# A change to a kernel

A Trainium2 kernel in raw Bass. Each change is traced through the code before it is run; then its result is given, and at the end why.

## The inputs

From the reference program:

~~~python
kernel_name = 'mk_sandwich_d1_jaxref_r8_60c4e7'
~~~

The reference program's inputs, by name, type and shape:

~~~text
L0_attn_x: float32 [2, 1024, 128]
L0_attn_Wq: float32 [128, 1024]
L0_attn_Wk: float32 [128, 1024]
L0_attn_Wv: float32 [128, 1024]
L0_attn_Wo: float32 [1024, 128]
L0_attn_bo: float32 [128]
L0_attn_rel_pos_bias: float32 [16, 128]
L0_ffn_Wfc_s: float32 [128, 512]
L0_ffn_bfc_s: float32 [512]
L0_ffn_Wproj_s: float32 [512, 128]
L0_ffn_bproj_s: float32 [128]
L0_ffn_Wr: float32 [128, 8]
L0_ffn_Wfc: float32 [8, 128, 512]
L0_ffn_bfc: float32 [8, 512]
L0_ffn_Wproj: float32 [8, 512, 128]
L0_ffn_bproj: float32 [8, 128]
~~~

## The kernel

This version passes the check below. Parts that the changes do not touch are left out, as marked.

~~~python
from contextlib import ExitStack
import concourse.bass as bass
from concourse import mybir
def transformer_block(
    nc: bass.Bass,
    x: bass.AP,
    Wq: bass.AP,
    Wk: bass.AP,
    Wv: bass.AP,
    Wo: bass.AP,
    bo: bass.AP,
    rel_pos_bias: bass.AP,
    Wfc_s: bass.AP,
    bfc_s: bass.AP,
    Wproj_s: bass.AP,
    bproj_s: bass.AP,
    Wr: bass.AP,
    Wfc: bass.AP,
    bfc: bass.AP,
    Wproj: bass.AP,
    bproj: bass.AP,
    out: bass.AP,
):
# ... lines 24 to 28 left out
    P = 128
    B, T, D = x.shape
    H, R = rel_pos_bias.shape
    HD = Wq.shape[1]
# ... lines 33 to 38 stand in the diff
    NC = QB // CH
    E = Wr.shape[1]
    NE = E + 1
    HID = Wfc_s.shape[1]
    HB = HID // P
    NCH = NB // CH
# ... lines 45 to 47 left out
    assert (P, D, R, DH, B, NC) == (128, 128, 128, 64, 2, 2)
# ... lines 49 to 52 left out
    G_UNIT = sum(GROUPS)
    G_HEAD = B * G_UNIT
    def group_of(s, g):
        return (s // QB) * G_UNIT + sum(GROUPS[: s % QB]) + g
# ... lines 57 to 63 stand in the diff
        for _c, _pv in enumerate((PV0, PV1)):
            for _s in sorted(set(_pv)):
                PV_SLOT[QB * _b + _s] = (_b, _c, _pv.index(_s), len(_pv) - _pv[::-1].index(_s))
            WO_SLOT[QB * _b + WO[_c]] = (_b, _c)
# ... lines 68 to 71 left out
             + [(n, c) for n in (1, 2) for c in range(NC, NCH)] + [(3, c) for c in range(NCH)])
    norms_to = lambda n, c: NORMS.index((n, c)) + 1
    SHARED_USE = sorted([(s, "qk", n, b, half) for s, (n, b, half) in QK_SLOT.items()]
                        + [(s % S, "wo", -(s // S), b, c) for s, (b, c) in WO_SLOT.items()])
# ... lines 76 to 81 stand in the diff
        def sb(name, shape, dt=f32):
            return ctx.enter_context(nc.sbuf_tensor(name, shape, dt))
        def pb(name, shape):
            return ctx.enter_context(nc.psum_tensor(name, shape, f32))
        def sem(name):
            return ctx.enter_context(nc.semaphore(name))
        x_sb = sb("x_sb", [P, NB, D])
        normed = sb("normed", [P, NB, D])
        acc = sb("acc", [P, NB, D])
        nT_hi = sb("nT_hi", [P, B * T], f32r)
        nT_lo = sb("nT_lo", [P, B * T], f32r)
        wqk = sb("wqk", [P, H, 2 * DH])
# ... lines 94 to 96 left out
        wo = sb("wo", [P, H, D])
        rel = sb("rel", [H, R])
        bias_line = sb("bias_line", [H, 3 * P])
        bias_all = sb("bias_all", [P, H, 2 * P])
        bias_b = [sb(f"bias_{b}", [P, 2 * P]) for b in range(B)]
        q_hl = [sb(f"q_hl{b}", [P, T], f32r) for b in range(B)]
        k_hl = [sb(f"k_hl{b}", [P, 2, T], f32r) for b in range(B)]
        v_raw = [sb(f"v_raw{b}", [P, QB, DH]) for b in range(B)]
        v_hl = [sb(f"v_hl{b}", [P, QB, 2 * DH], f32r) for b in range(B)]
        probs = [sb(f"probs{r}", [P, T]) for r in range(4)]
        pT_hi = [sb(f"pT_hi{c}", [P, CH * (c + 1), W], f32r) for c in range(NC)]
        pT_lo = [sb(f"pT_lo{c}", [P, CH * (c + 1), W], f32r) for c in range(NC)]
        oT = [sb(f"oT{c}", [P, W]) for c in range(NC)]
        head_out = [sb(f"head_out{c}", [P, W]) for c in range(NC)]
# ... lines 111 to 114 left out
        ident = sb("ident", [P, P])
        exchange = sb("exchange", [P, P])
        stats = sb("stats", [P, NB, 6])
        mv = sb("mv", [P, NB, 2])
        var_eps = sb("var_eps", [P, NB])
        std = sb("std", [P, NB])
        newton = sb("newton", [P, NB])
        rstd = sb("rstd", [P, NB])
        wv_hi = pT_hi[1][:, 0:2, :].rearrange("p a b -> p (a b)")
        wv_lo = pT_lo[1][:, 0:2, :].rearrange("p a b -> p (a b)")
# ... lines 125 to 146 stand in the diff
        out_ps = pb("out_ps", [P, W])
        shared_ps = pb("shared_ps", [P, W])
        banks = [score_ps[:, r * W:(r + 1) * W] for r in range(4)]
        def scores_of(i):
            return score_ps[:, i * W:(i + 1) * W] if i < CH else score_ps[:, (i % 2) * T:(i % 2 + 1) * T]
# ... lines 152 to 154 left out
        act_passed = sem("act_passed")
        dve_passed = sem("dve_passed")
        pool_passed = sem("pool_passed")
        x_loaded = [sem(f"x_loaded{c}") for c in range(NCH)]
        wqk_loaded = sem("wqk_loaded")
        wv_loaded = sem("wv_loaded")
# ... lines 161 to 167 stand in the diff
        bias_turned = sem("bias_turned")
        ident_ready = sem("ident_ready")
        pool_done = sem("pool_done")
# ... lines 171 to 210 left out
        moe_w_loaded = [sem(f"moe_w_loaded{i}") for i in range(2)]
# ... lines 212 to 214 left out
        logit_psum = sem("logit_psum")
        exp_ready = sem("exp_ready")
        logit_ready = sem("logit_ready")
# ... lines 218 to 231 stand in the diff
        x_blocks = x.rearrange("b (t p) d -> p (b t) d", p=P)
        out_blocks = out.rearrange("b (t p) d -> p (b t) d", p=P)
        @block.sync
        def _(sp):
            for c in range(NCH):
                sp.dma_start(x_sb[:, CH * c:CH * (c + 1), :],
                             x_blocks[:, CH * c:CH * (c + 1), :]).then_inc(x_loaded[c], 16)
            sp.wait_ge(dve_done, 2)
            sp.dma_start(bias_dram, bias_line[:]).then_inc(bias_line_stored, 16)
            sp.wait_ge(bias_line_stored, 16)
            sp.dma_start(bias_all[:], bass.AP(bias_dram.tensor, 0, [[1, P], [3 * P, H], [1, 2 * P]]))\
              .then_inc(bias_loaded, 16)
            for r in range(2):
                sp.dma_start(wo[r * DH:(r + 1) * DH, :, :],
                             Wo.rearrange("(h d) n -> d h n", h=H)).then_inc(wo_loaded, 16)
            def store_v(t):
                sp.wait_ge(v_evac_act, t + 1)
                sp.wait_ge(v_evac_dve, t + 1)
                sp.dma_start(v_dram[t * P:(t + 1) * P, :], probs[t % 4][:]).then_inc(v_stored[t % 4], 16)
            def load_v(h, b):
                src = bass.AP(v_dram.tensor, h * DH + b * T * HD, [[HD, P], [P * HD, QB], [1, DH]])
                sp.dma_start(v_raw[b][:], src).then_inc(v_loaded[b], 16)
            def place_qk(h, b):
                sp.wait_ge(qk_lo, h * (2 * B) + 2 * b + 2)
                for part in range(2):
                    sp.dma_start(q_hl[b][part * DH:(part + 1) * DH, :].bitcast(f32),
                                 k_hl[b][0:DH, part, :].bitcast(f32)).then_inc(q_copied[b], 16)
                sp.wait_ge(q_copied[b], h * 32 + 32)
                sp.dma_start(k_hl[b][0:DH, :, :].bitcast(f32), k_hl[b][DH:P, :, :].bitcast(f32))\
                  .then_inc(k_copied[b], 16)
            def head(h, last=False):
                if not (isinstance(h, int) and h == 0):
                    sp.wait_ge(v_ready, h * B)
                load_v(h, 1)
                place_qk(h, 1)
                if not last:
                    sp.wait_ge(v_ready, h * B + 1)
# ... lines 269 to 271 left out
            for t in range(NB):
                store_v(t)
            for r in range(4):
                sp.wait_ge(v_stored[r], 16 * (NB // 4))
            load_v(0, 0)
            head(0)
            with sp.Fori(1, H - 1) as h:
                head(h)
# ... lines 280 to 298 stand in the diff
                             normed[:, CH * c:CH * (c + 1), :]).then_inc(result_stored, 16)
            sp.wait_ge(result_stored, 16 * NCH)
        @block.gpsimd
        def _(pool):
            own = [0]
            def then_wait(ins):
                own[0] += 1
                ins.then_inc(pool_done, 1)
                pool.wait_ge(pool_done, own[0])
            then_wait(pool.memset(ident[:], 0.0))
            pool.affine_select(out=ident[:], in_=ident[:], compare_op=ALU.not_equal, fill=1.0, base=0,
                               pattern=[[-1, P]], channel_multiplier=1).then_inc(ident_ready, 1)
            then_wait(pool.memset(exchange[:], 0.0))
            pool.affine_select(out=exchange[:], in_=exchange[:], compare_op=ALU.not_equal, fill=1.0,
                               base=1 - P, pattern=[[1, P]], channel_multiplier=1).then_inc(ident_ready, 1)
            def split_wqk(h):
                pool.sem_inc(pool_passed, 1)
                pool.tensor_copy(wqk_hi[:], wqk[:, h, :]).then_inc(wqk_hi_done, 1)
                pool.wait_ge(wqk_hi_done, h + 1)
                pool.sem_inc(pool_passed, 1)
                pool.tensor_tensor(wqk_lo[:], wqk[:, h, :], wqk_hi[:], ALU.subtract).then_inc(wqk_ready, 1)
            def take_bias(h, b):
                pool.sem_inc(pool_passed, 1)
                pool.tensor_copy(bias_b[b][:], bias_all[:, h, :]).then_inc(bias_ready, 1)
            def zero_pads():
                for c in range(NC):
                    for part in (pT_hi, pT_lo):
                        zero = part[c][:, CH * c + CH - 1, (CH - 2) * P:(CH - 1) * P]
                        pool.tensor_scalar(zero, ident[:], 0.0, None, ALU.mult).then_inc(zeros_ready, 1)
            def split_v(h, b):
                n = h * B + b
                pool.wait_ge(v_loaded[b], h * 16 + 16)
                pool.sem_inc(pool_passed, 1)
                pool.tensor_copy(v_hl[b][:, :, 0:DH], v_raw[b][:]).then_inc(v_hi_done, 1)
                pool.wait_ge(v_hi_done, n + 1)
                pool.tensor_tensor(v_hl[b][:, :, DH:2 * DH], v_raw[b][:], v_hl[b][:, :, 0:DH],
                                   ALU.subtract).then_inc(v_ready, 1)
            def add_head(h, b, c):
                n = h * (B * NC) + b * NC + c
                pool.wait_ge(wo_scaled, n + 1)
                if not (isinstance(n, int) and n == 0):
                    pool.wait_ge(acc_added, n)
                blocks = slice(QB * b + CH * c, QB * b + CH * (c + 1))
                pool.tensor_tensor(acc[:, blocks, :], acc[:, blocks, :],
                                   head_out[c][:].rearrange("p (t d) -> p t d", d=D), ALU.add)\
# ... lines 344 to 368 left out
            split_wqk(0)
            pool.wait_ge(wv_hi_done, 1)
            pool.tensor_tensor(wv_lo, wv[:], wv_hi, ALU.subtract).then_inc(wv_split, 1)
# ... lines 372 to 386 stand in the diff
            split_v(0, 0)
            for s in range(S):
                slot(0, s, False, False)
            with pool.Fori(1, H - 1) as h:
                for s in range(S):
                    slot(h, s, True, False)
            for s in range(S):
# ... lines 394 to 404 stand in the diff
                if s in WO_SLOT:
                    if WO_SLOT[s] == (B - 1, NC - 1):
# ... lines 407 to 420 stand in the diff
            act.dma_start(wqk[:, :, 0:DH], Wq.rearrange("p (h d) -> p h d", h=H)).then_inc(wqk_loaded, 16)
            act.dma_start(wqk[:, :, DH:2 * DH], Wk.rearrange("p (h d) -> p h d", h=H)).then_inc(wqk_loaded, 16)
            act.dma_start(wv[:], Wv).then_inc(wv_loaded, 16)
# ... lines 424 to 427 left out
            def nT_evac(n, c):
                act.wait_ge(nT_psum, n * NCH + c + 1)
                act.activation(nT_hi[:, c * W:(c + 1) * W], trans_ps[c % 2][:], ACT.Copy)\
                   .then_inc(nT_hi_ready, 1)
            def split_qk_hi(h, b, half):
                act.wait_ge(qk_psum, h * (2 * B) + 2 * b + half + 1)
                if not (isinstance(h, int) and h == 0):
                    act.wait_ge(scores_ready, h * S + QB * b + QB - S)
                act.activation(k_hl[b][:, 0, half * W:(half + 1) * W], shared_ps[:], ACT.Copy).then_inc(qk_hi, 1)
# ... lines 437 to 439 left out
            act.activation(wqk[:, :, 0:DH], wqk[:, :, 0:DH], ACT.Copy, scale=SCALE).then_inc(wqk_scaled, 1)
# ... lines 441 to 443 left out
            act.activation(wv_hi, wv[:], ACT.Copy).then_inc(wv_hi_done, 1)
# ... lines 445 to 450 left out
            bias_flat = bias_all[:].rearrange("p h c -> p (h c)")
            for t in range(NB):
# ... lines 453 to 455 left out
                act.activation(probs[t % 4][:, 0:W], banks[(2 * t) % 4], ACT.Copy).then_inc(v_evac_act, 1)
                n = t - (NB - N_TURN)
                if n >= 0:
                    act.wait_ge(bias_turn_psum, n + 1)
                    act.activation(bias_flat[:, n * W:(n + 1) * W], trans_ps[n % 2][:], ACT.Copy)\
                       .then_inc(bias_turned, 1)
            for r in range(4):
                act.wait_ge(v_stored[r], 16 * (NB // 4))
            def exp(h, s):
                n = P * (s % QB + 1)
                act.wait_ge(min_ready, h * S + s + 1)
                act.activation(probs[s % 4][:, 0:n], scores_of(s % QB)[:, 0:n], ACT.Exp,
                               bias=row_min[:, s:s + 1], scale=-1.0,
                               accum_out=row_sum[:, s:s + 1]).then_inc(probs_ready, 1)
            def split_hi(h, s):
# ... lines 471 to 473 left out
                if q == 0 and not (isinstance(u, int) and u < NC):
                    act.wait_ge(oT_psum, u - (NC - 1))
                for g in range(GROUPS[i]):
# ... lines 477 to 479 left out
                    act.activation(pT_hi[c][:, CH * g:CH * g + m, q * P:(q + 1) * P],
                                   trans_ps[k % 2][:, 0:m * P].rearrange("p (m q) -> p m q", q=P),
                                   ACT.Copy).then_inc(pT_hi_ready, 1)
            def copy_oT(h, b, c, j0, j1):
# ... lines 484 to 486 left out
                act.activation(oT[c][:], out_ps[:], ACT.Copy).then_inc(oT_ready, 1)
            def slot(h, s, carried, last):
                if s >= LAG_ACT:
                    split_hi(h, s - LAG_ACT)
                elif carried:
# ... lines 492 to 503 left out
            with act.Fori(1, H - 1) as h:
# ... lines 505 to 517 left out
            root(2, 1)
            for c in range(NC):
                nT_evac(1, c)
# ... lines 521 to 550 stand in the diff
        def _(dve):
            own = [0]
            def then_wait(ins):
                own[0] += 1
                ins.then_inc(dve_done, 1)
                dve.wait_ge(dve_done, own[0])
            dve.memset(bias_line[:, 0:P], 0.0)
            then_wait(dve.memset(bias_line[:, 2 * P:3 * P], MASKED))
# ... lines 559 to 568 stand in the diff
                then_wait(last)
                dve.tensor_scalar(var_eps[:, lo:hi], mv[:, lo:hi, 1], EPS, None, ALU.add).then_inc(var_ready, 1)
            def inverse_std(n, c):
                lo, hi = CH * c, CH * (c + 1)
                r, v, t = rstd[:, lo:hi], var_eps[:, lo:hi], newton[:, lo:hi]
                dve.wait_ge(std_ready, norms_to(n, c))
                then_wait(dve.reciprocal(r, std[:, lo:hi]))
                then_wait(dve.tensor_tensor(t, r, r, ALU.mult))
# ... lines 577 to 585 stand in the diff
                dve.wait_ge(nT_hi_ready, n * NCH + c + 1)
                dve.tensor_tensor(nT_lo[:, c * W:(c + 1) * W], trans_ps[c % 2][:],
                                  nT_hi[:, c * W:(c + 1) * W], ALU.subtract).then_inc(nT_ready, 1)
            def split_qk_lo(h, b, half):
                cols = slice(half * W, (half + 1) * W)
                dve.wait_ge(qk_hi, h * (2 * B) + 2 * b + half + 1)
                dve.tensor_tensor(k_hl[b][:, 1, cols], shared_ps[:], k_hl[b][:, 0, cols],
                                  ALU.subtract).then_inc(qk_lo, 1)
            for c in range(NCH):
                dve.wait_ge(x_loaded[c], 16)
                moments(x_sb, c)
            for c in range(NCH):
                inverse_std(0, c)
                normalise(normed, x_sb, c).then_inc(normed_ready, 1)
# ... lines 600 to 604 left out
            for t in range(NB):
# ... lines 606 to 608 left out
                dve.tensor_copy(probs[t % 4][:, W:2 * W], banks[(2 * t + 1) % 4]).then_inc(v_evac_dve, 1)
            def row_minimum(h, s):
# ... lines 611 to 622 left out
                dve.sem_inc(dve_passed, 1)
                dve.tensor_tensor_reduce(out=ps[:, n - near:n], in0=ps[:, n - near:n],
                                         in1=bias_b[b][:, 2 * P - near:2 * P], scale=1.0, scalar=start,
                                         op0=ALU.add, op1=ALU.min,
                                         accum_out=row_min[:, s:s + 1]).then_inc(min_ready, 1)
            def split_lo(h, s):
                b, i = divmod(s, QB)
                c, q = divmod(i, CH)
                for g in range(GROUPS[i]):
                    k = group_of(s, g)
                    m = min(CH, i + 1 - CH * g)
                    dst = (slice(None), slice(CH * g, CH * g + m), slice(q * P, (q + 1) * P))
                    dve.wait_ge(pT_hi_ready, h * G_HEAD + k + 1)
                    dve.tensor_tensor(pT_lo[c][dst], trans_ps[k % 2][:, 0:m * P].rearrange("p (m q) -> p m q", q=P),
                                      pT_hi[c][dst], ALU.subtract).then_inc(pT_ready, 1)
# ... lines 638 to 643 left out
            def scale_head(h, b, c):
# ... lines 645 to 647 left out
                if not (isinstance(n, int) and n < NC):
                    dve.wait_ge(acc_added, n - (NC - 1))
                blocks = slice(QB * b + CH * c, QB * b + CH * (c + 1))
                dve.tensor_tensor(head_out[c][:].rearrange("p (t d) -> p t d", d=D),
                                  shared_ps[:].rearrange("p (t d) -> p t d", d=D),
                                  row_inv[:, blocks].unsqueeze(2).broadcast_to([P, CH, D]),
                                  ALU.mult).then_inc(wo_scaled, 1)
            def slot(h, s, carried, last):
# ... lines 656 to 658 left out
                elif carried:
# ... lines 660 to 671 left out
            with dve.Fori(1, H - 1) as h:
# ... lines 673 to 676 left out
            def norm_chunks(chunks):
                for c in chunks:
                    moments(acc, c)
                for c in chunks:
                    lo, hi = CH * c, CH * (c + 1)
                    inverse_std(1, c)
                    dve.tensor_tensor(shift[:, lo:hi], mv[:, lo:hi, 0], rstd[:, lo:hi], ALU.mult)
                    for t in range(lo, hi):
                        last = dve.scalar_tensor_tensor(out=x_sb[:, t, :], in0=acc[:, t, :],
                                                        scalar=rstd[:, t:t + 1], in1=x_sb[:, t, :],
                                                        op0=ALU.mult, op1=ALU.add)
                    then_wait(last)
                    moments(x_sb, c)
                for c in chunks:
                    inverse_std(2, c)
                    normalise(normed, x_sb, c).then_inc(normed_ready, 1)
# ... lines 693 to 701 left out
                    norm_chunks([0])
            norm_chunks([1])
            for c in range(NC):
# ... lines 705 to 738 stand in the diff
            dve.wait_ge(logit_psum, 1)
            lps = out_ps[:, 0:NB * E].rearrange("p (t e) -> p t e", e=E)
            each = lambda a: a.unsqueeze(2).broadcast_to([P, NB, E])
            then_wait(dve.tensor_reduce(top[0][:], lps, AX, ALU.max))
            dve.tensor_tensor(logit[:], lps, each(top[0][:]), ALU.subtract).then_inc(logit_ready, 1)
            dve.wait_ge(exp_ready, 1)
            prefer = order[:].unsqueeze(1).broadcast_to([P, NB, E])
            for i in range(2):
                then_wait(dve.tensor_reduce(top[i][:], rank[:], AX, ALU.max))
                then_wait(dve.tensor_tensor(pick[i][:], rank[:], each(top[i][:]), ALU.is_equal))
                then_wait(dve.tensor_tensor(pick[i][:], pick[i][:], prefer, ALU.mult))
                then_wait(dve.tensor_reduce(first[:], pick[i][:], AX, ALU.max))
                then_wait(dve.tensor_tensor(pick[i][:], pick[i][:], each(first[:]), ALU.is_equal))
                if i == 0:
                    then_wait(dve.scalar_tensor_tensor(
                        out=rank[:].rearrange("p t e -> p (t e)"), in0=pick[0][:].rearrange("p t e -> p (t e)"),
                        scalar=-2.0, in1=rank[:].rearrange("p t e -> p (t e)"), op0=ALU.mult, op1=ALU.add))
            then_wait(dve.tensor_tensor(first[:], top[0][:], top[1][:], ALU.add))
            then_wait(dve.reciprocal(first[:], first[:]))
# ... lines 758 to 788 stand in the diff
        def _(pe):
            def three(dst, w_hi, w_lo, m_hi, m_lo, start=True, stop=True):
                pe.matmul(dst, w_hi, m_hi, start=start, stop=False)
                pe.matmul(dst, w_hi, m_lo, start=False, stop=False)
                return pe.matmul(dst, w_lo, m_hi, start=False, stop=stop)
            def transposes(n, c):
# ... lines 795 to 797 left out
                for j in range(CH):
                    last = pe.transpose(trans_ps[c % 2][:, j * P:(j + 1) * P], normed[:, CH * c + j, :], ident[:])
                last.then_inc(nT_psum, 1)
            def project_qk(h, b, half):
                pe.wait_ge(wqk_ready, h + 1)
                cols = slice(b * T + half * W, b * T + (half + 1) * W)
                three(shared_ps[:], wqk_hi[:], wqk_lo[:], nT_hi[:, cols], nT_lo[:, cols]).then_inc(qk_psum, 1)
# ... lines 805 to 812 left out
            bias_flat = bias_all[:].rearrange("p h c -> p (h c)")
            pe.wait_ge(wv_split, 1)
            for t in range(NB):
                if t % CH == 0:
                    pe.wait_ge(nT_ready, t // CH + 1)
                for half in range(2):
                    if t >= 2:
                        pe.wait_ge(v_evac_act if half == 0 else v_evac_dve, t - 1)
                    cols, rows = slice(half * W, (half + 1) * W), slice(t * P, (t + 1) * P)
                    three(banks[(2 * t + half) % 4], nT_hi[:, rows], nT_lo[:, rows],
                          wv_hi[:, cols], wv_lo[:, cols]).then_inc(v_psum, 1)
                n = t - (NB - N_TURN)
                if n >= 0:
# ... lines 826 to 831 left out
                    pe.matmul(trans_ps[n % 2][:], exchange[:], bias_flat[:, n * W:(n + 1) * W],
                              start=True, stop=True).then_inc(bias_turn_psum, 1)
            def wait_shared(h, s, last):
                uses = [u for u in SHARED_USE if u[0] < s and not (isinstance(h, int) and h == 0 and u[2] < 0)
                        and not (last and u[2] > 0)]
                if isinstance(h, int) and h == 0 and not uses:
                    pe.wait_ge(qk_lo, NC)
                    return
                _, kind, n, b, part = uses[-1] if uses else SHARED_USE[-1]
                n = h + n if uses else h - 1
                if kind == "qk":
# ... lines 843 to 845 left out
            def scores(h, s):
# ... lines 847 to 849 left out
                if not (isinstance(h, int) and h == 0 and s < CH):
# ... lines 851 to 889 left out
            def project_out(h, b, c, j0, j1):
                if j0 == 0:
                    pe.wait_ge(oT_ready, h * (B * NC) + b * NC + c + 1)
                for j in range(j0, j1):
                    last = pe.matmul(shared_ps[:, j * P:(j + 1) * P], oT[c][:, j * P:(j + 1) * P],
# ... lines 895 to 897 left out
            def fillers(h, s, last):
                first = isinstance(h, int) and h == 0
                pieces = []
                for n, at in ((h - 1, s + S), (h, s)):
                    if at >= S and first:
# ... lines 903 to 926 left out
            for r in range(2):
                pe.wait_ge((v_evac_act, v_evac_dve)[r], NB)
# ... lines 929 to 931 left out
            with pe.Fori(1, H - 1) as h:
# ... lines 933 to 946 left out
            def logits():
                pe.wait_ge(wr_ready, 1)
                pe.wait_ge(nT_ready, 2 * NCH)
                for t in range(NB):
                    rows = slice(t * P, (t + 1) * P)
                    last = three(out_ps[:, t * E:(t + 1) * E], nT_hi[:, rows], nT_lo[:, rows], wr_hi[:], wr_lo[:])
                last.then_inc(logit_psum, 1)
            def hidden_units(e, c, i):
                for k in range(HB):
                    if not (isinstance(e, int) and e == 0 and c == 0):
                        pe.wait_ge(hidden_ready, e * (NCH * HB) + (c - 1) * HB + k + 1)
                    ws, ts = slice(k * P, (k + 1) * P), slice(c * W, (c + 1) * W)
# ... lines 959 to 972 stand in the diff
                for c in range(NCH):
                    hidden_units(e, c, i)
                    if c:
                        second_layer(e, c - 1, i)
                    else:
                        second_layer(before, NCH - 1, 1 - i)
# ... lines 979 to 998 stand in the diff
                hidden_units(0, c, 0)
# ... lines 1000 to 1020 stand in the diff
def kernel(**inputs):
    import numpy as _np
    import concourse.bacc as _bacc
# ... lines 1024 to 1027 left out
    for name in _INS:
        a = _np.ascontiguousarray(inputs[name])
        arrays[f"in_{name}"] = a
        args.append(nc.dram_tensor(f"in_{name}", a.shape, _mybir.dt.from_np(a.dtype), kind="ExternalInput").ap())
    shape = inputs["L0_attn_x"].shape
    args.append(nc.dram_tensor("out_0", shape, _mybir.dt.float32, kind="ExternalOutput").ap())
# ... lines 1034 to 1036 left out
~~~

## The check

Each version is built for the chip and then run in the instruction-level simulator with its race detector on. The run must end, and the outputs must be finite and agree with the reference within bounds. A version can fail by a data race, a semaphore race, a deadlock, NaN or inf, wrong values, a read of memory that it has not written, or a refusal by the build. The simulator fills memory that was never written with NaN and refuses most reads of bytes that still belong to an earlier tile.

## Change 1, to the kernel above

~~~diff
--- before.py
+++ after.py
@@ -33,6 +33,7 @@
     DH = HD // H
     NB = B * T // P
     QB = T // P
+    HI_BY_ACT = 2
     S = B * QB
     CH = 4
     W = CH * P
@@ -57,7 +58,7 @@
     PV_SLOT = {}
     WO_SLOT = {}
     PV0 = [7, 8, 9, 9]
-    PV1 = [10, 11, 12, 12, 12, 13, 13, 13]
+    PV1 = [11, 11, 11, 11, 13, 13, 13, 13]
     WO = [11, 15]
     QK = [0, 1]
     for _b in range(B):
@@ -76,6 +77,7 @@
     assert len({u[0] for u in SHARED_USE}) == len(SHARED_USE)
     N_TURN = H * 2 * P // W
     v_dram = nc.dram_tensor("v_scratch", (B * T, HD), f32, kind="Internal").ap()
+    gate_dram = nc.dram_tensor("gate_scratch", (E, B * T), f32, kind="Internal").ap()
     bias_dram = nc.dram_tensor("bias_scratch", (H, 3 * P), f32, kind="Internal").ap()
     ctx = ExitStack()
     with ctx:
@@ -125,22 +127,29 @@
         wfc_raw = [sb(f"wfc_raw{i}", [P, HID]) for i in range(2)]
         wfc_hi = [pT_hi[0][:, i, :] for i in range(2)]
         wfc_lo = [pT_lo[0][:, i, :] for i in range(2)]
-        wproj = [sb(f"wproj{i}", [P, HB, D]) for i in range(2)]
-        bfc_rows = sb("bfc_rows", [NE * HB, P])
-        bfc_cols = sb("bfc_cols", [P, NE * HB])
-        hidden = [[probs[2 * i + j] for j in range(2)] for i in range(2)]
+        wproj_raw = [sb(f"wproj_raw{i}", [P, HB, D]) for i in range(2)]
+        wproj_hi = [pT_hi[0][:, 2 + i, :].rearrange("p (k d) -> p k d", d=D) for i in range(2)]
+        wproj_lo = [pT_lo[0][:, 2 + i, :].rearrange("p (k d) -> p k d", d=D) for i in range(2)]
+        layer_bias = sb("layer_bias", [NE * HB + NE, P])
+        layer_bias_T = sb("layer_bias_T", [P, NE * HB + NE])
+        hidden = [[probs[2 * i + k // 2][:, (k % 2) * W:(k % 2 + 1) * W] for k in range(HB)] for i in range(2)]
+        hidden_hi = [[pT_hi[1][:, HB * i + k, :] for k in range(HB)] for i in range(2)]
+        hidden_lo = [[pT_lo[1][:, HB * i + k, :] for k in range(HB)] for i in range(2)]
         wr = sb("wr", [P, E])
         wr_hi = sb("wr_hi", [P, E], f32r)
         wr_lo = sb("wr_lo", [P, E], f32r)
-        bproj_blocks = sb("bproj_blocks", [CH * NE, W])
         logit = sb("logit", [P, NB, E])
         rank = sb("rank", [P, NB, E])
         pick = [sb(f"pick{i}", [P, NB, E]) for i in range(2)]
         order = sb("order", [P, E])
         top = [sb(f"top{i}", [P, NB]) for i in range(2)]
         first = sb("first", [P, NB])
-        gate = sb("gate", [P, NB, NE])
-        gate_T = wqk[0:CH * NE, 0:CH, :]
+        gate = sb("gate", [P, NB, E])
+        gate_T = wqk[0:CH * E, 0:CH, :]
+        gate_rows = [bias_all[:, i * (B * T // (2 * P)):(i + 1) * (B * T // (2 * P)), :].rearrange("p h c -> p (h c)")
+                     for i in range(2)]
+        gated = [head_out[c] for c in range(2)]
+        acc_T = acc[:].rearrange("p t d -> p (t d)")
         shift = sb("shift", [P, NB])
         score_ps = pb("score_ps", [P, 2 * T])
         trans_ps = [pb(f"trans_ps{r}", [P, W]) for r in range(2)]
@@ -161,7 +170,6 @@
         wo_loaded = sem("wo_loaded")
         rel_loaded = sem("rel_loaded")
         small_loaded = sem("small_loaded")
-        blocks_zeroed = sem("blocks_zeroed")
         bias_line_stored = sem("bias_line_stored")
         bias_loaded = sem("bias_loaded")
         bias_turn_psum = sem("bias_turn_psum")
@@ -218,14 +226,21 @@
         gate_ready = sem("gate_ready")
         gate_T_psum = sem("gate_T_psum")
         gate_T_ready = sem("gate_T_ready")
-        bias_added = sem("bias_added")
-        bias_psum = sem("bias_psum")
-        bfc_T_psum = sem("bfc_T_psum")
-        bfc_ready = sem("bfc_ready")
+        layer_bias_psum = sem("layer_bias_psum")
+        layer_bias_ready = sem("layer_bias_ready")
         fc_psum = sem("fc_psum")
+        wproj_hi_done = sem("wproj_hi_done")
+        wproj_ready = sem("wproj_ready")
         hidden_ready = sem("hidden_ready")
+        hidden_hi_act = sem("hidden_hi_act")
+        hidden_hi_dve = sem("hidden_hi_dve")
+        hidden_lo_ready = sem("hidden_lo_ready")
         moe_psum = sem("moe_psum")
+        gated_ready = sem("gated_ready")
         moe_added = sem("moe_added")
+        gates_stored = sem("gates_stored")
+        gates_loaded = [sem(f"gates_loaded{i}") for i in range(2)]
+        moe_out_psum = sem("moe_out_psum")
         result_ready = sem("result_ready")
         result_stored = sem("result_stored")
         block = ctx.enter_context(nc.Block())
@@ -280,19 +295,32 @@
             head(H - 1, last=True)
             def load_expert(i, wf, wp):
                 sp.dma_start(wfc_raw[i][:], wf).then_inc(moe_w_loaded[i], 16)
-                sp.dma_start(wproj[i][:], wp).then_inc(moe_w_loaded[i], 16)
+                sp.dma_start(wproj_raw[i][:], wp).then_inc(moe_w_loaded[i], 16)
             load_expert(0, Wfc_s, Wproj_s.rearrange("(k p) n -> p k n", p=P))
             load_expert(1, Wfc[0, :, :], Wproj[0, :, :].rearrange("(k p) n -> p k n", p=P))
             def expert_src(e):
                 return (bass.AP(Wfc.tensor, (e - 1) * (D * HID), [[HID, P], [1, HID]]),
                         bass.AP(Wproj.tensor, (e - 1) * (D * HID), [[D, P], [P * D, HB], [1, D]]))
             def reload(e, i):
-                sp.wait_ge(moe_psum, (e - 1) * NCH)
+                sp.wait_ge(wproj_ready, e - 1)
                 load_expert(i, *expert_src(e))
-            with sp.Fori(2, NE - 1, 2) as e:
-                reload(e, 0)
-                reload(e + 1, 1)
-            reload(NE - 1, 0)
+            def load_gates(e, i):
+                if not (isinstance(e, int) and e <= 2):
+                    sp.wait_ge(gated_ready, (e - 1) * NCH)
+                sp.dma_start(gate_rows[i], bass.AP(gate_dram.tensor, (e - 1) * (B * T), [[0, P], [1, B * T]]))\
+                  .then_inc(gates_loaded[i], 16)
+            reload(2, 0)
+            sp.wait_ge(gate_T_ready, 1)
+            for j in range(CH):
+                sp.dma_start(bass.AP(gate_dram.tensor, j * P, [[B * T, E], [W, NCH], [1, P]]),
+                             gate_T[j * E:(j + 1) * E, :, :]).then_inc(gates_stored, 16)
+            sp.wait_ge(gates_stored, 16 * CH)
+            load_gates(1, 1)
+            load_gates(2, 0)
+            with sp.Fori(3, NE - 1, 2) as e:
+                for i in range(2):
+                    reload(e + i, 1 - i)
+                    load_gates(e + i, 1 - i)
             for c in range(NCH):
                 sp.wait_ge(result_ready, c + 1)
                 sp.dma_start(out_blocks[:, CH * c:CH * (c + 1), :],
@@ -372,15 +400,12 @@
             zero_pads()
             pool.dma_start(acc[:], bass.AP(bo.tensor, 0, [[0, P], [0, NB], [1, D]])).then_inc(acc_started, 16)
             pool.dma_start(wr[:], Wr).then_inc(small_loaded, 16)
-            pool.dma_start(bfc_rows[0:HB, :], bfc_s.rearrange("(k p) -> k p", p=P)).then_inc(small_loaded, 16)
-            pool.dma_start(bfc_rows[HB:NE * HB, :], bfc.rearrange("e (k p) -> (e k) p", p=P)).then_inc(small_loaded, 16)
-            pool.memset(bproj_blocks[:], 0.0).then_inc(blocks_zeroed, 1)
-            pool.wait_ge(blocks_zeroed, 1)
-            for j in range(CH):
-                row, cols = j * NE, slice(j * D, (j + 1) * D)
-                pool.dma_start(bproj_blocks[row:row + 1, cols],
-                               bproj_s.rearrange("(a n) -> a n", a=1)).then_inc(small_loaded, 16)
-                pool.dma_start(bproj_blocks[row + 1:row + NE, cols], bproj).then_inc(small_loaded, 16)
+            for first_row, biases in ((0, bfc_s.rearrange("(k p) -> k p", p=P)),
+                                      (HB, bfc.rearrange("e (k p) -> (e k) p", p=P)),
+                                      (NE * HB, bproj_s.rearrange("(a n) -> a n", a=1)),
+                                      (NE * HB + 1, bproj)):
+                pool.dma_start(layer_bias[first_row:first_row + biases.shape[0], :], biases)\
+                    .then_inc(small_loaded, 16)
             pool.wait_ge(bias_turned, N_TURN)
             take_bias(0, 0)
             pool.wait_ge(acc_started, 16)
@@ -394,11 +419,33 @@
                 slot(H - 1, s, True, True)
             def split_wfc(e, i):
                 pool.wait_ge(moe_w_loaded[i], (e - i) * 16 + 32)
+                if not (isinstance(e, int) and e < 2):
+                    pool.wait_ge(fc_psum, (e - 1) * (NCH * HB))
                 pool.sem_inc(pool_passed, 1)
                 pool.tensor_copy(wfc_hi[i], wfc_raw[i][:]).then_inc(wfc_hi_done, 1)
                 pool.wait_ge(wfc_hi_done, e + 1)
                 pool.tensor_tensor(wfc_lo[i], wfc_raw[i][:], wfc_hi[i], ALU.subtract).then_inc(wfc_ready, 1)
-            pool.wait_ge(small_loaded, 16 * (3 + 2 * CH))
+            def split_wproj(e, i):
+                if not (isinstance(e, int) and e < 2):
+                    pool.wait_ge(moe_psum, (e - 1) * NCH)
+                pool.sem_inc(pool_passed, 1)
+                pool.tensor_copy(wproj_hi[i], wproj_raw[i][:]).then_inc(wproj_hi_done, 1)
+                pool.wait_ge(wproj_hi_done, e + 1)
+                pool.tensor_tensor(wproj_lo[i], wproj_raw[i][:], wproj_hi[i], ALU.subtract).then_inc(wproj_ready, 1)
+            def add_expert(e, c):
+                pool.wait_ge(gated_ready, e * NCH + c + 1)
+                if not (isinstance(e, int) and e == 1):
+                    pool.wait_ge(moe_added, (e - 2) * NCH + c + 1)
+                cols = slice(c * W, (c + 1) * W)
+                pool.sem_inc(pool_passed, 1)
+                pool.tensor_tensor(acc_T[:, cols], acc_T[:, cols], gated[c % 2][:], ALU.add).then_inc(moe_added, 1)
+            def expert(e, i):
+                split_wfc(e + 1, i)
+                add_expert(e, 0)
+                split_wproj(e + 1, i)
+                for c in range(1, NCH):
+                    add_expert(e, c)
+            pool.wait_ge(small_loaded, 16 * 5)
             then_wait(pool.tensor_copy(wr_hi[:], wr[:]))
             pool.tensor_tensor(wr_lo[:], wr[:], wr_hi[:], ALU.subtract).then_inc(wr_ready, 1)
             for s in range(S, TAIL):
@@ -407,14 +454,15 @@
                         pool.wait_ge(oT_psum, H * B * NC - 1)
                         split_wfc(0, 0)
                     add_head(H - 1, *WO_SLOT[s])
+            split_wproj(0, 0)
             split_wfc(1, 1)
-            def resplit(e, i):
-                pool.wait_ge(fc_psum, (e - 1) * (NCH * HB))
-                split_wfc(e, i)
-            with pool.Fori(2, NE - 1, 2) as e:
-                resplit(e, 0)
-                resplit(e + 1, 1)
-            resplit(NE - 1, 0)
+            split_wproj(1, 1)
+            expert(1, 0)
+            with pool.Fori(2, NE - 2, 2) as e:
+                expert(e, 1)
+                expert(e + 1, 0)
+            for c in range(NCH):
+                add_expert(NE - 1, c)
         @block.scalar
         def _(act):
             act.dma_start(rel[:], rel_pos_bias).then_inc(rel_loaded, 16)
@@ -521,30 +569,36 @@
             for n in (1, 2):
                 for c in range(NC, NCH):
                     root(n, c)
-            def gelu(e, c, i):
-                for k in range(HB):
-                    act.wait_ge(fc_psum, e * (NCH * HB) + c * HB + k + 1)
+            def hidden_units(e, c):
+                def high(k):
+                    act.wait_ge(hidden_ready, e * (NCH * HB) + c * HB + k + 1)
                     if k == 0 and not (isinstance(e, int) and e == 0 and c < 2):
                         act.wait_ge(moe_psum, e * NCH + c - 1)
                     act.sem_inc(act_passed, 1)
-                    act.activation(hidden[c % 2][k // 2][:, (k % 2) * W:(k % 2 + 1) * W], banks[k],
-                                   ACT.Gelu_apprx_tanh, bias=bfc_cols[:, bass.ds(e * HB + k, 1)]).then_inc(hidden_ready, 1)
-            act.wait_ge(bfc_T_psum, 1)
-            act.activation(bfc_cols[:], shared_ps[:, 0:NE * HB], ACT.Copy).then_inc(bfc_ready, 1)
-            act.wait_ge(bfc_ready, 1)
-            gelu(0, 0, 0)
-            gelu(0, 1, 0)
+                    act.activation(hidden_hi[c % 2][k], hidden[c % 2][k], ACT.Copy).then_inc(hidden_hi_act, 1)
+                for k in range(HB):
+                    act.wait_ge(fc_psum, e * (NCH * HB) + c * HB + k + 1)
+                    if not (isinstance(e, int) and e == 0 and c < 2):
+                        act.wait_ge(hidden_lo_ready, e * (NCH * HB) + (c - 2) * HB + k + 1)
+                    act.sem_inc(act_passed, 1)
+                    act.activation(hidden[c % 2][k], banks[k], ACT.Gelu_apprx_tanh,
+                                   bias=layer_bias_T[:, bass.ds(e * HB + k, 1)]).then_inc(hidden_ready, 1)
+                    if 0 < k <= HI_BY_ACT:
+                        high(k - 1)
+            act.wait_ge(layer_bias_psum, 1)
+            act.activation(layer_bias_T[:], shared_ps[:, 0:NE * HB + NE], ACT.Copy).then_inc(layer_bias_ready, 1)
+            act.wait_ge(layer_bias_ready, 1)
+            hidden_units(0, 0)
+            hidden_units(0, 1)
             for c in range(NC, NCH):
                 nT_evac(1, c)
             act.wait_ge(logit_ready, 1)
             act.activation(rank[:], logit[:], ACT.Exp).then_inc(exp_ready, 1)
-            gelu(0, 2, 0)
-            gelu(0, 3, 0)
-            with act.Fori(1, NE - 1, 2) as e:
+            hidden_units(0, 2)
+            hidden_units(0, 3)
+            with act.Fori(1, NE - 1) as e:
                 for c in range(NCH):
-                    gelu(e, c, 1)
-                for c in range(NCH):
-                    gelu(e + 1, c, 0)
+                    hidden_units(e, c)
             for c in range(NCH):
                 root(3, c)
         @block.vector
@@ -559,10 +613,10 @@
             dve.wait_ge(rel_loaded, 16)
             then_wait(dve.tensor_scalar(bias_line[:, P:2 * P], rel[:], rel[:, 0:1], SCALE,
                                         ALU.subtract, ALU.mult))
-            def moments(src, c):
+            def moments(src, c, first=0):
                 lo, hi = CH * c, CH * (c + 1)
                 for t in range(lo, hi):
-                    last = dve.bn_stats(stats[:, t, :], src[:, t, :])
+                    last = dve.bn_stats(stats[:, t, :], src[:, t - first, :])
                 then_wait(last)
                 for t in range(lo, hi):
                     last = dve.bn_aggr(mv[:, t, :], stats[:, t, :])
@@ -577,9 +631,9 @@
                 then_wait(dve.tensor_tensor(t, t, v, ALU.mult))
                 then_wait(dve.tensor_scalar(t, t, -0.5, 1.5, ALU.mult, ALU.add))
                 then_wait(dve.tensor_tensor(r, r, t, ALU.mult))
-            def normalise(dst, src, c):
+            def normalise(dst, src, c, first=0):
                 for t in range(CH * c, CH * (c + 1)):
-                    last = dve.tensor_scalar(dst[:, t, :], src[:, t, :], mv[:, t, 0:1], rstd[:, t:t + 1],
+                    last = dve.tensor_scalar(dst[:, t, :], src[:, t - first, :], mv[:, t, 0:1], rstd[:, t:t + 1],
                                              ALU.subtract, ALU.mult)
                 return last
             def nT_evac(n, c):
@@ -705,34 +759,41 @@
                 nT_evac(1, c)
             dve.wait_ge(acc_added, H * B * NC)
             norm_chunks(range(NC, NCH))
+            def split_hidden(e, c):
+                for k in range(HB):
+                    raw, hi, lo = (a[c % 2][k] for a in (hidden, hidden_hi, hidden_lo))
+                    if k == 0 and not (isinstance(e, int) and e == 0 and c < 2):
+                        dve.wait_ge(moe_psum, e * NCH + c - 1)
+                    if k < HI_BY_ACT:
+                        dve.wait_ge(hidden_hi_act, (e * NCH + c) * HI_BY_ACT + k + 1)
+                    else:
+                        dve.wait_ge(hidden_ready, e * (NCH * HB) + c * HB + k + 1)
+                        dve.sem_inc(dve_passed, 1)
+                        dve.tensor_copy(hi, raw).then_inc(hidden_hi_dve, 1)
+                        dve.wait_ge(hidden_hi_dve, (e * NCH + c) * (HB - HI_BY_ACT) + k - HI_BY_ACT + 1)
+                    dve.sem_inc(dve_passed, 1)
+                    dve.tensor_tensor(lo, raw, hi, ALU.subtract).then_inc(hidden_lo_ready, 1)
+            def gate_expert(e, c, i):
+                cols = slice(c * W, (c + 1) * W)
+                bias = layer_bias_T[:, bass.ds(NE * HB + e, 1)]
+                dve.wait_ge(moe_psum, e * NCH + c + 1)
+                if isinstance(e, int) and e == 0:
+                    dve.tensor_scalar(acc_T[:, cols], trans_ps[c % 2][:], bias, None, ALU.add)\
+                       .then_inc(gated_ready, 1)
+                    return
+                if c == 0:
+                    dve.wait_ge(gates_loaded[i], (e + i) * 8)
+                if not (isinstance(e, int) and e == 1 and c < 2):
+                    dve.wait_ge(moe_added, (e - 1) * NCH + c - 1)
+                dve.sem_inc(dve_passed, 1)
+                dve.scalar_tensor_tensor(out=gated[c % 2][:], in0=trans_ps[c % 2][:], scalar=bias,
+                                         in1=gate_rows[i][:, cols], op0=ALU.add, op1=ALU.mult)\
+                   .then_inc(gated_ready, 1)
+            dve.wait_ge(layer_bias_ready, 1)
+            split_hidden(0, 0)
             for c in range(NC, NCH):
                 nT_evac(1, c)
-            def add_expert(e, c):
-                dve.wait_ge(moe_psum, e * NCH + c + 1)
-                if not (isinstance(e, int) and e == 0):
-                    dve.wait_ge(moe_added, e * NCH + c - NCH + 1)
-                elif c == NCH - 1:
-                    dve.wait_ge(bias_added, NCH)
-                for j in range(CH):
-                    t = CH * c + j
-                    product = trans_ps[c % 2][:, j * P:(j + 1) * P]
-                    if isinstance(e, int) and e == 0 and c < NCH - 1:
-                        last = dve.tensor_copy(acc[:, t, :], product)
-                    else:
-                        last = dve.scalar_tensor_tensor(out=acc[:, t, :], in0=product,
-                                                        scalar=gate[:, t, bass.ds(e, 1)], in1=acc[:, t, :],
-                                                        op0=ALU.mult, op1=ALU.add)
-                last.then_inc(moe_added, 1)
-            def add_biases(c):
-                dve.wait_ge(bias_psum, c + 1)
-                product = (shared_ps, out_ps)[c % 2][:].rearrange("p (t d) -> p t d", d=D)
-                blocks = acc[:, CH * c:CH * (c + 1), :]
-                if c < NCH - 1:
-                    dve.wait_ge(moe_added, c + 1)
-                    dve.tensor_tensor(blocks, blocks, product, ALU.add).then_inc(bias_added, 1)
-                else:
-                    dve.tensor_copy(blocks, product).then_inc(bias_added, 1)
-            add_expert(0, 0)
+            split_hidden(0, 1)
             for k in range(E):
                 last = dve.memset(order[:, k:k + 1], float(E - k))
             then_wait(last)
@@ -758,31 +819,37 @@
             for i in range(2):
                 then_wait(dve.tensor_tensor(top[i][:], top[i][:], first[:], ALU.mult))
                 then_wait(dve.tensor_tensor(pick[i][:], pick[i][:], each(top[i][:]), ALU.mult))
-            then_wait(dve.memset(gate[:, :, 0:1], 1.0))
-            dve.tensor_tensor(gate[:, :, 1:NE], pick[0][:], pick[1][:], ALU.add).then_inc(gate_ready, 1)
-            add_expert(0, 1)
+            dve.tensor_tensor(gate[:], pick[0][:], pick[1][:], ALU.add).then_inc(gate_ready, 1)
+            gate_expert(0, 0, 0)
+            split_hidden(0, 2)
+            gate_expert(0, 1, 0)
             dve.wait_ge(gate_T_psum, 1)
-            dve.tensor_copy(gate_T, out_ps[0:CH * NE, :].rearrange("p (c q) -> p c q", q=P))\
+            dve.tensor_copy(gate_T, out_ps[0:CH * E, :].rearrange("p (c q) -> p c q", q=P))\
                .then_inc(gate_T_ready, 1)
-            add_biases(0)
-            add_biases(1)
-            add_expert(0, 2)
-            add_biases(2)
-            add_biases(3)
+            split_hidden(0, 3)
+            gate_expert(0, 2, 0)
             for t in range(NB):
                 dve.tensor_scalar(x_sb[:, t, :], x_sb[:, t, :], shift[:, t:t + 1], None, ALU.subtract)
-            add_expert(0, 3)
-            dve.wait_ge(bias_added, NCH)
-            with dve.Fori(1, NE - 1) as e:
+            def expert(e, i, before):
                 for c in range(NCH):
-                    add_expert(e, c)
+                    split_hidden(e, c)
+                    if c:
+                        gate_expert(e, c - 1, i)
+                    else:
+                        gate_expert(before, NCH - 1, 1 - i)
+            expert(1, 1, 0)
+            with dve.Fori(2, NE - 2, 2) as e:
+                expert(e, 0, e - 1)
+                expert(e + 1, 1, e)
+            expert(NE - 1, 0, NE - 2)
+            gate_expert(NE - 1, NCH - 1, 0)
             for c in range(NCH):
-                add_expert(NE - 1, c)
-                dve.wait_ge(moe_added, (NE - 1) * NCH + c + 1)
-                moments(acc, c)
+                blocks = slice(CH * c, CH * (c + 1))
+                moe_out = banks[c].rearrange("p (t d) -> p t d", d=D)
+                dve.wait_ge(moe_out_psum, c + 1)
+                moments(moe_out, c, CH * c)
                 inverse_std(3, c)
-                then_wait(normalise(normed, acc, c))
-                blocks = slice(CH * c, CH * (c + 1))
+                then_wait(normalise(normed, moe_out, c, CH * c))
                 dve.tensor_tensor(normed[:, blocks, :], normed[:, blocks, :], x_sb[:, blocks, :], ALU.add)\
                    .then_inc(result_ready, 1)
         @block.tensor
@@ -959,14 +1026,14 @@
                     three(banks[k], wfc_hi[i][:, ws], wfc_lo[i][:, ws], nT_hi[:, ts], nT_lo[:, ts])\
                         .then_inc(fc_psum, 1)
             def second_layer(e, c, i):
-                pe.wait_ge(hidden_ready, e * (NCH * HB) + c * HB + HB)
+                pe.wait_ge(hidden_lo_ready, e * (NCH * HB) + c * HB + HB)
+                if c == 0:
+                    pe.wait_ge(wproj_ready, e + 1)
                 if not (isinstance(e, int) and e == 0 and c < 2):
-                    pe.wait_ge(moe_added, e * NCH + c - 1)
-                for j in range(CH):
-                    for k in range(HB):
-                        o = (k % 2) * W + j * P
-                        last = pe.matmul(trans_ps[c % 2][:, j * P:(j + 1) * P], hidden[c % 2][k // 2][:, o:o + P],
-                                         wproj[i][:, k, :], start=k == 0, stop=k == HB - 1)
+                    pe.wait_ge(gated_ready, e * NCH + c - 1)
+                for k in range(HB):
+                    last = three(trans_ps[c % 2][:], wproj_hi[i][:, k, :], wproj_lo[i][:, k, :],
+                                 hidden_hi[c % 2][k], hidden_lo[c % 2][k], start=k == 0, stop=k == HB - 1)
                 last.then_inc(moe_psum, 1)
             def expert(e, i, before):
                 pe.wait_ge(wfc_ready, e + 1)
@@ -979,20 +1046,15 @@
             def transpose_gates():
                 pe.wait_ge(gate_ready, 1)
                 for c in range(NCH):
-                    last = pe.transpose(out_ps[0:CH * NE, c * P:(c + 1) * P],
+                    last = pe.transpose(out_ps[0:CH * E, c * P:(c + 1) * P],
                                         gate[:, CH * c:CH * (c + 1), :].rearrange("p j e -> p (j e)"), ident[:])
                 last.then_inc(gate_T_psum, 1)
-            def gated_biases(c):
-                pe.wait_ge(gate_T_ready, 1)
-                if c >= 2:
-                    pe.wait_ge(bias_added, c - 1)
-                pe.matmul((shared_ps, out_ps)[c % 2][:], gate_T[:, c, :], bproj_blocks[:],
-                          start=True, stop=True).then_inc(bias_psum, 1)
             for c in range(NC):
                 transposes(1, c)
             pe.wait_ge(wo_scaled, H * B * NC)
-            pe.wait_ge(small_loaded, 16 * (3 + 2 * CH))
-            pe.transpose(shared_ps[:, 0:NE * HB], bfc_rows[:], ident[0:NE * HB, 0:NE * HB]).then_inc(bfc_T_psum, 1)
+            pe.wait_ge(small_loaded, 16 * 5)
+            rows = NE * HB + NE
+            pe.transpose(shared_ps[:, 0:rows], layer_bias[:], ident[0:rows, 0:rows]).then_inc(layer_bias_psum, 1)
             pe.wait_ge(wfc_ready, 1)
             for c in range(NC):
                 pe.wait_ge(nT_ready, NCH + c + 1)
@@ -1000,21 +1062,23 @@
             for c in range(NC, NCH):
                 transposes(1, c)
             pe.wait_ge(nT_ready, 2 * NCH)
+            logits()
             second_layer(0, 0, 0)
-            logits()
             hidden_units(0, 2, 0)
             second_layer(0, 1, 0)
+            hidden_units(0, 3, 0)
             transpose_gates()
-            hidden_units(0, 3, 0)
-            gated_biases(0)
-            gated_biases(1)
             second_layer(0, 2, 0)
-            gated_biases(2)
-            gated_biases(3)
             with pe.Fori(1, NE - 1, 2) as e:
                 expert(e, 1, e - 1)
                 expert(e + 1, 0, e)
             second_layer(NE - 1, NCH - 1, 0)
+            for c in range(NCH):
+                pe.wait_ge(moe_added, (NE - 2) * NCH + c + 1)
+                for j in range(CH):
+                    t = CH * c + j
+                    last = pe.transpose(banks[c][:, j * P:(j + 1) * P], acc_T[:, t * P:(t + 1) * P], ident[:])
+                last.then_inc(moe_out_psum, 1)
 _INS = ["L0_attn_x", "L0_attn_Wq", "L0_attn_Wk", "L0_attn_Wv", "L0_attn_Wo", "L0_attn_bo",
         "L0_attn_rel_pos_bias", "L0_ffn_Wfc_s", "L0_ffn_bfc_s", "L0_ffn_Wproj_s", "L0_ffn_bproj_s",
         "L0_ffn_Wr", "L0_ffn_Wfc", "L0_ffn_bfc", "L0_ffn_Wproj", "L0_ffn_bproj"]
~~~

### Trace

1. Diff in order.
 - `HI_BY_ACT = 2`; `PV1` becomes `[11,11,11,11,13,13,13,13]`.
 - New DRAM `gate_dram`.
 - Buffers: `wproj_raw`, `wproj_hi/lo` in rows 2 and 3 of `pT_hi/lo[0]`, `hidden_hi/lo` in `pT_hi/lo[1]`, `layer_bias`, `layer_bias_T`, `gate_rows` in `bias_all`, `gated` in `head_out`, `acc_T` over `acc`; `bproj_blocks` removed.
 - Semaphores: new `wproj_*`, `hidden_hi_*`, `hidden_lo_ready`, `gated_ready`, `gates_*`, `moe_out_psum`, `layer_bias_psum` and `layer_bias_ready`; `blocks_zeroed`, `bias_added`, `bias_psum`, `bfc_T_psum` and `bfc_ready` removed.
 - SP: `reload` waits `wproj_ready`; gates are stored and loaded.
 - Pool: bias loads, `split_wproj`, `add_expert`, new loop.
 - ACT: `hidden_units`, with `act.Fori(1, NE - 1)`.
 - DVE: `split_hidden`, `gate_expert`, new loop, final norm from `banks[c]`.
 - PE: transposed second layer, logits moved, final transposes.

2. Sizes. `store_v` moves `probs` of T = 1024 columns into rows of HD, so HD = 1024 and H = 16. QB = 8, NB = 16, W = 512, NCH = 4. `wfc_hi` is one 512-wide row, so HID = 512 and HB = 4. PE's `Fori(1, NE - 1, 2)` with bodies e and e+1 fixes NE as odd. NE = 9 serves as the example; the argument in step 8 uses NE symbolically as well.

3. `PV1`. For b = 0 the slots become 11 (j 0..3) and 13 (j 4..7); for b = 1 they become 19 and 21. Keys 7, 8, 9, 11, 13, 15, 16, 17, 19, 21 are distinct. The first piece starts later than slot 10 and the last still ends at 13, so `oT_psum` keeps its order. The filler lines are left out; the printed lines show no fault.

4. Do the aliases conflict with attention? `split_wfc(0, 0)` on Pool follows `pool.wait_ge(oT_psum, H * B * NC - 1)`, that is 63, so the last c = 0 PV is done and all of `pT[0]` is free for `split_wproj(0, 0)`. `hidden_hi` in `pT_hi[1]` is written after `fc_psum`, and PE issued those matmuls after `pe.wait_ge(wo_scaled, H * B * NC)`. `head_out` is free after DVE's `wait_ge(acc_added, H * B * NC)`. `bias_all` takes 8 rows of 256 per half, 2048 columns each, and 16 rows exist. SP writes it only after `gate_T_ready`. All four hold.

5. Biases and gates. `small_loaded` receives `wr` plus four DMAs, hence `16 * 5`. Rows: 4 + 32 + 1 + 8 = 45 = NE*HB + NE, each written before the transpose. `gate_T` row j*E+e, chunk c, column q goes to DRAM at e*2048 + c*512 + j*128 + q, which is the token order of `nT`. All four stores are awaited with 64, as the Trainium skill's DMA page requires before a dependent DMA. `gates_loaded[i]`: expert 1 waits 16, expert 2 16, expert 3 32, expert 4 32, matching one load per use.

6. Pool and SP loops. SP: reload(2); then e = 3, 5, 7 reload 3..8. `reload(3, 1)` waits `wproj_ready` 2, so `wproj_raw[1]` has been split. Pool: `expert(1, 0)` splits 2; e = 2, 4, 6 split 3..8; the final loop adds expert 8. `split_wfc(4, 0)` waits `moe_w_loaded[0]` 96, the third load. `gated[c % 2]` is rewritten after `moe_added` (e-1)*4 + c-1, which counts the add two chunks back. The counts agree.

7. DVE and PE loops. DVE: `expert(1, 1, 0)`, then e = 2, 4, 6 cover 2..7, then `expert(NE - 1, 0, NE - 2)`. PE: e = 1, 3, 5, 7 cover 1..8. `second_layer` waits `hidden_lo_ready` e*16 + c*4 + 4, and DVE posts four per chunk. In a middle trip, e = 3, c = 1: PE waits `gated_ready` 12, met by `gate_expert(2, 3)` in DVE's expert 3, c = 0. No cycle there. The prologue order logits, second(0,0), hidden(0,2), second(0,1), hidden(0,3), `transpose_gates`, second(0,2) also meets ACT's and DVE's orders.

8. ACT's loop. Before: `with act.Fori(1, NE - 1, 2) as e:` with `gelu(e, c, 1)` and `gelu(e + 1, c, 0)`, so trips 1, 3, 5, 7 reached expert 8. After: `with act.Fori(1, NE - 1) as e:` with one `hidden_units(e, c)` per chunk. Is the end exclusive? `sp.Fori(1, H - 1)` is preceded by head 0 and followed for SP by `head(H - 1, last=True)`, and the old `dve.Fori(1, NE - 1)` was followed by `add_expert(NE - 1, c)`. Both give an exclusive end. The new ACT loop therefore runs e = 1..NE-2, that is 1..7. Does anything run expert NE-1 afterwards? The next lines are `for c in range(NCH): root(3, c)` and then `@block.vector`. Nothing calls `hidden_units(NE - 1, c)`.

9. Consequence in numbers. `hidden_ready` is incremented only in ACT's `hidden_units`: experts 0..7 times 16 = 128. PE in expert 8, chunk 0 waits `e * 16 + (c - 1) * 4 + k + 1` = 125..128, which passes, and posts four `fc_psum`. It then issues `second_layer(7, 3)`. Chunk 1 waits `hidden_ready` 129, which never comes. DVE's `split_hidden(8, 0)` waits `hidden_hi_act` (8*4+0)*2 + 1 = 65, while ACT posted 64. ACT stands in `root(3, 0)`, whose input is the variance that DVE posts only in the final `moments`, behind the stuck `split_hidden`. Its wait line is left out, but PE and DVE are stuck regardless of it: no later ACT line increments `hidden_ready` or `hidden_hi_act`. Pool waits `gated_ready` 33 for `add_expert(8, 0)`, and SP waits `result_ready` 1.

10. Remaining end. The final transposes write `banks[c]`, each with its own bank, and wait `moe_added` 28 + c + 1 out of 32; DVE reads after `moe_out_psum`. This would be ordered, but it is never reached.

11. Weighing. No earlier race, shape fault or space growth was found; SBUF use falls by about 2 KiB. The missing last expert on ACT is certain on every schedule. The run is forecast to stop with PE waiting on `hidden_ready` 129 and DVE on `hidden_hi_act` 65: a deadlock.

Verdict before the run: it deadlocks (chance of passing: 3 in 100).

### Result

The version deadlocked.

~~~text
DeadlockException: Deadlock detected!
simulate(): machine quiescent with 15 timeline(s) still parked — deadlock:
  The program has branches, so an instruction said to be still to come may never run.
  Core 0: PE is stuck at I-4822 (Matmult, kernel.py:858): hidden_ready (Sem180) is 128 and must be >= 129. Everything found on this core that adds to it has run; ACT I-1437 (Activation, kernel.py:584) is the last in program order.
  Core 0: DVE is stuck at I-3045 (EventSemaphore, just before kernel.py:775): hidden_hi_act (Sem181) is 64 and must be >= 65. Everything found on this core that adds to it has run; ACT I-1431 (Activation, kernel.py:578) is the last in program ord
~~~

## Trying a fix

Steps 8 and 9 found this fault. The message's `hidden_ready` at 128, short of 129 on PE, and `hidden_hi_act` at 64, short of 65 on DVE, are their counts. The repair must give ACT expert `NE - 1` before `root(3, c)`; extending the loop end does so.

~~~diff
--- before.py
+++ after.py
@@ -597,5 +597,5 @@
             hidden_units(0, 2)
             hidden_units(0, 3)
-            with act.Fori(1, NE - 1) as e:
+            with act.Fori(1, NE) as e:
                 for c in range(NCH):
                     hidden_units(e, c)
~~~

With the exclusive end at `NE`, ACT serves experts 1 to 8, so `hidden_ready` reaches 144 and `hidden_hi_act` 72, which PE and DVE need. The waits inside use counts linear in `e` that already held for seven experts. The new risk is the tail never reached before: the last `moe_added` waits, the transposes into `banks[c]` and the norm that reads PSUM. Their printed counts agree, and no buffer grows. Chance of passing: 87 in 100.

The patched version passed the check.

The patched version passes, which confirms the missing ACT expert and that no further fault that the check can see lay behind it; it was not run on a chip. The patch cures the fault and adds no order beyond the missing work. It gives up nothing of the change: the loop keeps one expert per trip. A separate `hidden_units(NE - 1, c)` for each chunk after the loop would serve as well.

## Why change 1 failed

The loop end is exclusive, and a producer must post, in its loop and around it, at least as many increments as its consumers await. The rule comes from the code. Before the change the same bounds with step 2 and a second body for `e + 1` reached expert `NE - 1`. The Trainium skill's "Debugging Trainium Hangs" page names unsatisfiable semaphore waits as a cause of hangs, so a chip would hang too (not run).

The trace in hindsight. The forecast of the deadlock was right, and steps 8 and 9 decided it.

Step 9 has one false detail: "Pool waits `gated_ready` 33 for `add_expert(8, 0)`". DVE stops in `split_hidden(8, 0)`, ahead of `gate_expert(7, 3)`, so `gated_ready` stays at 31 and Pool waits for 32 in `add_expert(7, 3)`.

Step 3 rested on left-out filler lines, and step 9's ACT position rests on a left-out wait. Step 7 states the prologue order without tracing it. The patched version's pass settles the doubts about steps 3 and 7 for the simulator only; it does not show where ACT stood in the failing run.

To carry over. When the step, the bounds or the number of bodies of a hardware loop change, as where a loop unrolled by two is folded back to one body per trip, recount the last trip against the exclusive end, and compare the producer's total increments with the highest value that each consumer awaits.
